# Vector-engine attention pipeline: combine, LayerNorm statistics and linear-attention normalisation split into finer stages and interleaved

A Trainium2 kernel in raw Bass, reviewed for correctness before it was run.

## The reference

~~~python
import numpy as np
import jax
import jax.numpy as jnp
def _softmax(x, axis=-1):
    return jax.nn.softmax(x, axis=axis)
def _gelu(x):
    return jax.nn.gelu(x, approximate=True)
def _silu(x):
    return jax.nn.silu(x)
def _sigmoid(x):
    return jax.nn.sigmoid(x)
def _layernorm(x, axis=-1, eps=1e-05):
    m = jnp.mean(x, axis=axis, keepdims=True)
    v = jnp.var(x, axis=axis, keepdims=True)
    return (x - m) / jnp.sqrt(v + eps)
def _scatter_add(tgt, idx, src, axis=0):
    return tgt.at[idx].add(src)
def _segment_sum(src, seg, n):
    return jax.ops.segment_sum(src, seg, n)
kernel_name = 'mk_macaron_d1_jaxref_r8_ae141d'
def setup_inputs(seed: int=0):
    np.random.seed(seed)
    _w = jnp.asarray
    def _L0_attn_setup():
        import jax, jax.numpy as jnp
        import numpy as np
        B, T, D, H, R = (4, 512, 128, 16, 32)
        DH = D // H
        key = jax.random.key(seed)
        ks = jax.random.split(key, 5)
        s = 0.02
        return {'x': jax.random.normal(ks[0], (B, T, D), dtype=jnp.float32), 'Wq': jax.random.normal(ks[1], (D, D), dtype=jnp.float32) * s, 'bq': jnp.zeros((D,), dtype=jnp.float32), 'Wd': jax.random.normal(ks[2], (D, R), dtype=jnp.float32) * s, 'bd': jnp.zeros((R,), dtype=jnp.float32), 'Wu': jax.random.normal(ks[3], (R, 2 * D), dtype=jnp.float32) * s, 'bu': jnp.zeros((2 * D,), dtype=jnp.float32), 'Wo': jax.random.normal(ks[4], (D, D), dtype=jnp.float32) * s, 'bo': jnp.zeros((D,), dtype=jnp.float32)}
    _L0_attn_in = _L0_attn_setup()
    def _L0_ffn_setup():
        import jax, jax.numpy as jnp
        import numpy as np
        D_MODEL = 128
        D_FF = 512
        NUM_EXPERTS = 8
        TOP_K = 2
        BATCH = 4
        SEQ = 256
        key = jax.random.key(seed)
        ks = jax.random.split(key, 8)
        s = 0.02
        x = jax.random.normal(ks[0], (BATCH, SEQ, D_MODEL), dtype=jnp.float32)
        router_w = jax.random.normal(ks[1], (D_MODEL, NUM_EXPERTS), dtype=jnp.float32) * s
        router_b = jnp.zeros((NUM_EXPERTS,), dtype=jnp.float32)
        W1 = jax.random.normal(ks[2], (NUM_EXPERTS, D_MODEL, D_FF), dtype=jnp.float32) * s
        b1 = jnp.zeros((NUM_EXPERTS, D_FF), dtype=jnp.float32)
        W2 = jax.random.normal(ks[3], (NUM_EXPERTS, D_FF, D_MODEL), dtype=jnp.float32) * s
        b2 = jnp.zeros((NUM_EXPERTS, D_MODEL), dtype=jnp.float32)
        return {'x': x, 'router_w': router_w, 'router_b': router_b, 'W1': W1, 'b1': b1, 'W2': W2, 'b2': b2}
    _L0_ffn_in = _L0_ffn_setup()
    _d = {'L0_attn_x': _L0_attn_in['x'], 'L0_attn_Wq': _L0_attn_in['Wq'], 'L0_attn_bq': _L0_attn_in['bq'], 'L0_attn_Wd': _L0_attn_in['Wd'], 'L0_attn_bd': _L0_attn_in['bd'], 'L0_attn_Wu': _L0_attn_in['Wu'], 'L0_attn_bu': _L0_attn_in['bu'], 'L0_attn_Wo': _L0_attn_in['Wo'], 'L0_attn_bo': _L0_attn_in['bo'], 'L0_ffn_router_w': _L0_ffn_in['router_w'], 'L0_ffn_router_b': _L0_ffn_in['router_b'], 'L0_ffn_W1': _L0_ffn_in['W1'], 'L0_ffn_b1': _L0_ffn_in['b1'], 'L0_ffn_W2': _L0_ffn_in['W2'], 'L0_ffn_b2': _L0_ffn_in['b2']}
    _x0 = _d['L0_attn_x']
    _d['L0_attn_x'] = jax.random.normal(jax.random.fold_in(jax.random.key(seed), 1), (16, 256, 128), dtype=_x0.dtype)
    del _x0
    return _d
def reference(L0_attn_x, L0_attn_Wq, L0_attn_bq, L0_attn_Wd, L0_attn_bd, L0_attn_Wu, L0_attn_bu, L0_attn_Wo, L0_attn_bo, L0_ffn_router_w, L0_ffn_router_b, L0_ffn_W1, L0_ffn_b1, L0_ffn_W2, L0_ffn_b2):
    def _L0_attn_ref(x, Wq, bq, Wd, bd, Wu, bu, Wo, bo):
        import jax, jax.numpy as jnp
        import numpy as np
        B, T, D, H, R = (4, 512, 128, 16, 32)
        DH = D // H
        b, t = (x.shape[0], x.shape[1])
        q = (x @ Wq + bq).reshape(b, t, H, DH)
        kv = ((x @ Wd + bd) @ Wu + bu).reshape(b, t, H, 2 * DH)
        k, v = (kv[..., :DH], kv[..., DH:])
        q = jax.nn.elu(q) + 1.0
        k = jax.nn.elu(k) + 1.0
        context = jnp.einsum('bthd,bthe->bhde', k, v)
        out = jnp.einsum('bthd,bhde->bthe', q, context)
        k_sum = k.sum(axis=1)
        z = 1.0 / (jnp.einsum('bthd,bhd->bth', q, k_sum) + 1e-06)
        out = out * z[..., None]
        return out.reshape(b, t, D) @ Wo + bo
    def _L0_ffn_ref(x, router_w, router_b, W1, b1, W2, b2):
        import jax, jax.numpy as jnp
        import numpy as np
        D_MODEL = 128
        D_FF = 512
        NUM_EXPERTS = 8
        TOP_K = 2
        BATCH = 4
        SEQ = 256
        logits = jnp.einsum('bsd,de->bse', x, router_w) + router_b
        topk_scores, topk_idx = jax.lax.top_k(logits, TOP_K)
        topk_gates = jax.nn.softmax(topk_scores, axis=-1)
        onehot = jax.nn.one_hot(topk_idx, NUM_EXPERTS, dtype=x.dtype)
        combine = jnp.einsum('bsk,bske->bse', topk_gates, onehot)
        combine_e = jnp.moveaxis(combine, -1, 0)
        def expert_step(acc, params):
            w1, bb1, w2, bb2, c = params
            h = jax.nn.relu(jnp.einsum('bsd,df->bsf', x, w1) + bb1)
            y = jnp.einsum('bsf,fd->bsd', h, w2) + bb2
            return (acc + y * c[..., None], None)
        out, _ = jax.lax.scan(expert_step, jnp.zeros_like(x), (W1, b1, W2, b2, combine_e))
        return out
    x = L0_attn_x
    x = x + 0.5 * _L0_ffn_ref(_layernorm(x, axis=-1), L0_ffn_router_w, L0_ffn_router_b, L0_ffn_W1, L0_ffn_b1, L0_ffn_W2, L0_ffn_b2)
    x = x + _L0_attn_ref(_layernorm(x, axis=-1), L0_attn_Wq, L0_attn_bq, L0_attn_Wd, L0_attn_bd, L0_attn_Wu, L0_attn_bu, L0_attn_Wo, L0_attn_bo)
    x = x + 0.5 * _L0_ffn_ref(_layernorm(x, axis=-1), L0_ffn_router_w, L0_ffn_router_b, L0_ffn_W1, L0_ffn_b1, L0_ffn_W2, L0_ffn_b2)
    return x
_drawn_inputs = setup_inputs
def setup_inputs(seed=0):
    import zlib
    import numpy as np
    out = dict(_drawn_inputs(seed))
    spreads = {'L0_attn_bq': (0.0, 2.0),
     'L0_attn_bd': (0.0, 0.8),
     'L0_attn_bu': (0.0, 0.314),
     'L0_attn_bo': (0.0, 0.1),
     'L0_ffn_router_b': (0.0, 0.1),
     'L0_ffn_b1': (0.0, 0.372),
     'L0_ffn_b2': (0.0, 0.1)}
    factors = {'L0_attn_Wq': 22.752, 'L0_attn_Wd': 8.0, 'L0_attn_Wu': 8.0}
    for name, (base, spread) in spreads.items():
        noise = np.random.default_rng([zlib.crc32(name.encode()), seed]).standard_normal(out[name].shape)
        drawn = base * np.exp(spread * noise) if base else spread * noise
        out[name] = jnp.asarray(drawn.astype(out[name].dtype))
    for name, factor in factors.items():
        out[name] = (out[name] * factor).astype(out[name].dtype)
    return out
~~~

## The kernel before

This version passed the check below.

Parts that the change does not touch are left out, as marked.

~~~python
import concourse.bass as bass
from concourse import mybir
from contextlib import ExitStack
def build_macaron_block(nc, x, Wq, bq, Wd, bd, Wu, bu, Wo, bo, router_w, router_b, W1, b1, W2, b2, out):
    fp32, f32r, bf16, i32 = mybir.dt.float32, mybir.dt.float32r, mybir.dt.bfloat16, mybir.dt.int32
    ALU, ACT, AX = mybir.AluOpType, mybir.ActivationFunctionType, mybir.AxisListType
    P = 128
    B, TB, D = x.shape
    NTOK = B * TB
    T = NTOK // P
    PT = TB // P
    UNITS = B
    E, F = b1.shape
    K = 2
    FC = F // P
    R = Wd.shape[1]
    HD = 8
    H = D // HD
    UNROLL = 4
    TILES_MOST = (NTOK * K + E * (P - 1)) // P
    S = -(-TILES_MOST // (2 * UNROLL)) * 2 * UNROLL
    LAG = 7
    GB = YB = 4
    BIG = 3.0e38
    UP_AT, DOWN_AT = 1, 3
    GT = 4
    OB = 3
    OW = 8
    ROUNDS = T * K // OW
    BEHIND = 5
    x_rows = x.rearrange("b t d -> (b t) d")
    out_rows = out.rearrange("b t d -> (b t) d")
    xn_dram = nc.dram_tensor("normed_rows", (NTOK, D), fp32, kind="Internal").ap()
    y_dram = nc.dram_tensor("expert_rows", (NTOK * K, D), fp32, kind="Internal").ap()
    ctx = ExitStack()
    with ctx:
        def sb(name, shape, dt=fp32):
            return ctx.enter_context(nc.sbuf_tensor(name, shape, dt))
        def sem(name):
            return ctx.enter_context(nc.semaphore(name))
        X = sb("X", [P, T, D])
# ... lines 42 to 78 left out
        GROUPS = T // GT
# ... lines 80 to 83 left out
        LG = sb("LG", [P, T, E])
# ... lines 85 to 103 left out
        A = sb("A", [P, OB, OW, P], bf16)
# ... lines 105 to 115 left out
        YL = 4
# ... lines 117 to 125 left out
        bank = [ctx.enter_context(nc.psum_tensor(f"bank{i}", [P, 512], fp32)) for i in range(8)]
        s_x, s_w, s_wraw, s_bias = [sem(f"x_group_loaded{g}") for g in range(T // GT)], sem("small_weights"), [sem(f"W_part_loaded{c}") for c in range(4)], sem("biases")
        s_const = sem("constants")
        CONSTS, FIXED = 13, 5
# ... lines 130 to 168 left out
        def w_raw(c):
            return w_part(c, 1).bitcast(fp32)
        def pipeline(eng, count, unroll, buffers, stages):
            deepest = max(lag for lag, _ in stages)
            first = -(-(deepest + 2) // unroll) * unroll
# ... lines 174 to 187 left out
        def tile_pipeline(eng, load_up, load_down, stages):
# ... lines 189 to 193 left out
            def peeled(s):
                for lag, body in stages:
                    n = s - lag
                    if 0 <= n < S:
                        e = None
                        if (lag == UP_AT and load_up) or (lag == DOWN_AT and load_down):
                            table = eid_up if lag == UP_AT else eid_down
                            e, = experts_of(table, lag, slice(n + lag, n + lag + 1))
                        body(n, n % UNROLL, n // UNROLL, e)
            first = 2 * UNROLL
            for s in range(first):
                peeled(s)
            with eng.Fori(0, (S - first) // first) as i:
                for j in range(first):
                    if j % UNROLL == 0:
                        start = bass.ds(i * first + first + j, UNROLL)
                        ups = experts_of(eid_up, UP_AT, start) if load_up else None
                        downs = experts_of(eid_down, DOWN_AT, start) if load_down else None
                    for lag, body in stages:
                        n = first + j - lag
                        e = ups[j % UNROLL] if lag == UP_AT and load_up else downs[j % UNROLL] if lag == DOWN_AT and load_down else None
                        body(i * first + n, n % UNROLL, i * 2 + n // UNROLL, e)
            for s in range(S, S + max(lag for lag, _ in stages)):
                peeled(s)
        block = ctx.enter_context(nc.Block())
        @block.sync
        def _(sp):
# ... lines 221 to 231 left out
            for c in range(4):
                e0, e1 = (c % 2) * E // 2, (c % 2 + 1) * E // 2
                sp.dma_start(w_raw(c), W1[e0:e1, :, :].rearrange("e p f -> p e f") if c < 2 else
                             W2[e0:e1, :, :].rearrange("e (c p) d -> p (e c) d", p=P)).then_inc(s_wraw[c], 16)
            for g in range(1, GROUPS, 2):
# ... lines 237 to 244 left out
            def store_normed(u, r, q):
                wait(sp, norm["r"]["s_xn"], u + 1)
                sp.dma_start(xn_dram[bass.ds(u * (PT * P), PT * P), :].rearrange("(t p) d -> p t d", p=P),
                             norm["r"]["xn"][:, r % 2, :, :]).then_inc(s_xs[r % 2], 16)
            def load_y(layer, buffers):
                def body(u, r, q):
                    wait(sp, s_c1, (u + layer * UNITS - buffers + 1) * PT)
                    sp.dma_start(yb[:, r, :, :, :],
                                 y_dram[bass.ds(u * (PT * K * P), PT * K * P), :].rearrange("(t k p) d -> p t k d", p=P, k=K)
                                 ).then_inc(s_yl[r], 16)
                return body
            def all_scattered(layer):
                for b in range(YB):
                    wait(sp, s_s[b], 16 * (S // YB) * (layer + 1))
            all_scattered(0)
            pipeline(sp, UNITS, 2, 2, [(0, load_y(0, 2)), (7, store_normed)])
            all_scattered(1)
            def store_out(u, r, q):
                wait(sp, s_c1, (u + UNITS + 1) * PT)
                sp.dma_start(out_rows[bass.ds(u * (PT * P), PT * P), :].rearrange("(t p) d -> p t d", p=P),
                             X[:, bass.ds(u * PT, PT), :]).then_inc(s_out, 16)
            pipeline(sp, UNITS, YL, YL, [(0, load_y(1, YL)), (3, store_out)])
            sp.wait_ge(s_out, 16 * UNITS)
        @block.gpsimd
        def _(po):
            G = nc.gpsimd
# ... lines 271 to 282 left out
            G.affine_select(out=head_mask[:, :, :], in_=head_mask[:, :, :], compare_op=ALU.is_ge, fill=0.0, base=0,
                            pattern=[[-HD, H], [0, HD]], channel_multiplier=1).then_inc(s_cz, 1)
            po.wait_ge(s_cz, 6)
            G.affine_select(out=head_mask[:, :, :], in_=head_mask[:, :, :], compare_op=ALU.is_gt, fill=0.0, base=HD,
                            pattern=[[HD, H], [0, HD]], channel_multiplier=-1).then_inc(s_const, 1)
            G.affine_select(out=head_of[:, :], in_=head_of[:, :], compare_op=ALU.is_ge, fill=0.0, base=0,
                            pattern=[[-HD, H]], channel_multiplier=1).then_inc(s_cz, 1)
            po.wait_ge(s_cz, 7)
            G.affine_select(out=head_of[:, :], in_=head_of[:, :], compare_op=ALU.is_gt, fill=0.0, base=HD,
                            pattern=[[HD, H]], channel_multiplier=-1).then_inc(s_const, 1)
            G.memset(ones_bf[:, :], 1.0).then_inc(s_const, 1)
            G.memset(ones_e[:, :], 1.0).then_inc(s_const, 1)
# ... lines 295 to 306 left out
            def rstd(n):
                N = norm[n]
                def body(u, r, q):
                    mv = N["mv"][:, r, :, :]
                    wait(po, N["s_mv"], u + 1)
                    wait(po, N["s_xn"], u - 1)
                    G.tensor_tensor(N["ve"][:, r, :], mv[:, :, 1], eps[:, 0:PT], ALU.add).then_inc(N["s_ve"], 1)
                    G.tensor_tensor(N["nm"][:, r, :], mv[:, :, 0], minus_one[:, 0:PT], ALU.mult)
                    wait(po, N["s_ve"], u + 1)
                    G.tensor_tensor(N["rs"][:, r, :], N["ve"][:, r, :], minus_half[:, 0:PT], ALU.pow).then_inc(N["s_pw"], 1)
                    wait(po, N["s_pw"], u + 1)
                    G.tensor_tensor(N["shift"][:, r, :], N["nm"][:, r, :], N["rs"][:, r, :], ALU.mult).then_inc(N["s_rs"], 1)
                return body
            def x_plus_bo(u, r, q):
                po.wait_ge(s_const, CONSTS)
                wait(po, s_c1, (u + 1) * PT)
                wait(po, s_x2, u - 1)
                G.tensor_tensor(xb[:, r, :, :], X[:, bass.ds(u * PT, PT), :], bo_all[:, :].unsqueeze(1).to_broadcast([P, PT, D]), ALU.add).then_inc(s_xb, 1)
            for g in range(GROUPS):
                t = slice(g * GT, (g + 1) * GT)
                po.wait_ge(s_mv0, g + 1)
                G.tensor_tensor(ve0[:, t], mv0[:, t, 1], eps[:, :], ALU.add).then_inc(s_ve0, 1)
                G.tensor_tensor(nm0[:, t], mv0[:, t, 0], minus_one[:, :], ALU.mult)
                po.wait_ge(s_ve0, g + 1)
                G.tensor_tensor(rs0[:, t], ve0[:, t], minus_half[:, :], ALU.pow).then_inc(s_pw0, 1)
                po.wait_ge(s_pw0, g + 1)
                G.tensor_tensor(shift0[:, t], nm0[:, t], rs0[:, t], ALU.mult).then_inc(s_rs0, 1)
            for c in (2, 3):
                po.wait_ge(s_wh, c + 1)
                G.tensor_tensor(w_part(c, 1), w_raw(c), w_part(c, 0), ALU.subtract).then_inc(s_split[1], 1)
            def destinations(layer):
                def body(c, r):
                    wait(po, s_oh, layer * ROUNDS + c + 1)
                    G.tensor_tensor(Hp[:, r, :, 1, :], Hh[:, r, :, :],
                                    dest[:, :, :].rearrange("p t k -> p (t k)")[:, c * OW:(c + 1) * OW].unsqueeze(2).to_broadcast([P, OW, S]),
                                    ALU.mult).then_inc(s_hd, 1)
                for c in range(ROUNDS):
                    body(c, c % OB)
            for layer in range(2):
                if layer == 1:
                    po.wait_ge(s_w, 160)
                    pipeline(po, UNITS, 4, 2, [(3, x_plus_bo), (0, rstd("a")), (4, rstd("r"))])
                destinations(layer)
                po.wait_ge(s_idx, layer + 1)
                if layer == 0:
                    po.wait_ge(s_xs0, 16 * GROUPS // 2)
                else:
                    for b in range(2):
                        po.wait_ge(s_xs[b], 16 * (UNITS // 2))
                for n in range(S + LAG):
                    if n < S:
                        wait(po, s_gT, layer * S + n - GB + 1)
                        G.indirect_dma_start(out=xg[:, n % GB, :], out_offset=None, in_=xn_dram,
                                             in_offset=bass.IndirectOffsetOnAxis(ap=idx_in[:, n:n + 1], axis=0),
                                             bounds_check=NTOK - 1, oob_is_err=False).then_inc(s_g[n % GB], 16)
                    m = n - LAG
                    if m >= 0:
                        po.wait_ge(s_y, layer * S + m + 1)
                        G.indirect_dma_start(out=y_dram, out_offset=bass.IndirectOffsetOnAxis(ap=idx_out[:, m:m + 1], axis=0),
                                             in_=yt[:, m % YB, :], in_offset=None,
                                             bounds_check=K * NTOK - 1, oob_is_err=False).then_inc(s_s[m % YB], 16)
        @block.scalar
        def _(act):
            A_ = nc.scalar
            def copy_xT(n):
                N = norm[n]
                def body(u, r, q):
                    wait(act, N["s_tp"], u + 1)
                    wait(act, N["s_use"], u - 1)
                    A_.activation(N["xT"][:, r, :], bank[0][:, 0:PT * P], ACT.Copy).then_inc(N["s_xT"], 1)
                return body
            def normalise(n):
                N = norm[n]
                def body(u, r, q):
                    act.wait_ge(s_const, CONSTS)
                    wait(act, N["s_rs"], u + 1)
                    wait(act, N["s_tp"], u - 1)
                    if n == "r":
                        wait(act, s_xs[r], 16 * q)
                    for j in range(PT):
                        last = A_.activation(N["xn"][:, r, j, :], X[:, bass.ds(u * PT + j, 1), :].rearrange("p a d -> p (a d)"),
                                             ACT.Identity, scale=N["rs"][:, r, j:j + 1], bias=N["shift"][:, r, j:j + 1])
                    last.then_inc(N["s_xn"], 1)
                return body
            def first_copy_xT(g):
                act.wait_ge(s_tp0, g + 1)
# ... lines 393 to 410 left out
            def payloads(layer):
                def body(c, r):
                    wait(act, s_oh, layer * ROUNDS + c + 1)
                    A_.activation(Hp[:, r, :, 0, :], Hh[:, r, :, :], ACT.Copy, scale=part[:, 0:1]).then_inc(s_hp, 1)
                for c in range(ROUNDS):
                    body(c, c % OB)
            def gates(layer):
                act.wait_ge(s_dm, layer + 1)
# ... lines 419 to 450 left out
            act.wait_ge(s_fix, FIXED)
            pipeline(act, UNITS, 4, 2, [(1, copy_xT("a")), (2, k_v), (BEHIND, normalise("r")), (1, q_c), (BEHIND, copy_xT("r")),
                                     (0, normalise("a")), (3, out_T)])
            gates(1)
# ... lines 455 to 457 left out
        def _(pe):
            M = nc.tensor
            def transpose_x(n):
                N = norm[n]
                def body(u, r, q):
                    wait(pe, N["s_xn"], u + 1)
                    if n == "a":
                        wait(pe, norm["r"]["s_xT"], u - BEHIND + 1)
                    else:
                        wait(pe, norm["a"]["s_xT"], min(u + BEHIND, UNITS) if isinstance(u, int) else u + BEHIND)
                    for j in range(PT):
                        last = M.transpose(bank[0][:, j * P:(j + 1) * P], N["xn"][:, r, j, :], ident[:, :])
                    last.then_inc(N["s_tp"], 1)
                return body
            def logits(u, r, q):
                wait(pe, norm["r"]["s_xT"], u + 1)
                for j in range(PT):
                    last = M.matmul(bank[7][:, bass.ds(u * (PT * E) + j * E, E)], norm["r"]["xT"][:, r, j * P:(j + 1) * P], rw[:, :],
                                    start=True, stop=True)
                last.then_inc(s_pl, 1)
# ... lines 478 to 483 left out
            def slots(layer):
# ... lines 485 to 487 left out
                M.matmul(bank[1][:, 0:T * E], below[:, :], m, start=True, stop=True).then_inc(s_rank, 1)
                def body(c, r):
                    wait(pe, s_hp, layer * ROUNDS + c + 1)
                    wait(pe, s_hd, layer * ROUNDS + c + 1)
                    for j in range(OW):
                        first = c == 0 and j == 0
                        final = c == ROUNDS - 1 and j == OW - 1
                        last = M.matmul(bank[2][:, 0:2 * S], A[:, r, j, :], Hp[:, r, j, :, :].rearrange("p a s -> p (a s)"),
                                        start=first, stop=final, skip_group_check=True)
                    last.then_inc(s_acc, 1)
                for c in range(ROUNDS):
                    body(c, c % OB)
            def experts(layer):
                base = layer * S
# ... lines 502 to 505 left out
                def up(n, r, q, e):
                    o = bank[2 + r % 2][:, :]
                    w = W1p[:, :, :, :].rearrange("p e a f -> p (e a f)")
                    wait(pe, s_xl, base + n + 1)
                    M.matmul(o, xh[:, r % 2, :], w[:, bass.ds(e * (2 * F), F)], start=True, stop=False)
                    M.matmul(o, xl[:, r % 2, :], w[:, bass.ds(e * (2 * F), F)], start=False, stop=False)
                    M.matmul(o, xh[:, r % 2, :], w[:, bass.ds(e * (2 * F) + F, F)], start=False, stop=True).then_inc(s_up, 1)
                def transpose_hidden(n, r, q, e):
                    wait(pe, s_hb, base + n + 1)
# ... lines 515 to 517 left out
                def down(n, r, q, e):
# ... lines 519 to 522 left out
                    for c in range(FC):
                        wc = w[:, bass.ds(e * (2 * F) + c * 2 * D, 2 * D)]
                        M.matmul(o, hh[:, r % 2, c * P:(c + 1) * P], wc, start=(c == 0), stop=False)
                        last = M.matmul(o, hl[:, r % 2, c * P:(c + 1) * P], wc, start=False, stop=(c == FC - 1))
# ... lines 527 to 545 left out
            def q_c(u, r, q):
                N = norm["a"]
# ... lines 548 to 551 left out
            def k_v(u, r, q):
# ... lines 553 to 557 left out
                last.then_inc(s_kv, 1)
            def context(u, r, q):
                wait(pe, s_k, u + 1)
                wait(pe, s_cx, 2 * u)
                for j in range(PT):
                    last = M.matmul(bank[4][:, 0:D + 1], kk[:, r, j, :], v1[:, r, j, :], start=(j == 0), stop=(j == PT - 1))
                last.then_inc(s_cp, 1)
            def out_z(u, r, q):
                wait(pe, s_q, u + 1)
                wait(pe, s_cx, 2 * (u + 1))
                wait(pe, s_on, u)
                for j in range(PT):
                    last = M.matmul(bank[5][:, j * (D + H):(j + 1) * (D + H)], qT[:, r, j * P:(j + 1) * P], cx[:, r, :],
                                    start=True, stop=True)
                last.then_inc(s_oz, 1)
            def transpose_out(u, r, q):
                wait(pe, s_on, u + 1)
                wait(pe, s_oT, u)
                for j in range(PT):
                    last = M.transpose(bank[6][:, j * P:(j + 1) * P], on[:, r, j, :], ident[:, :])
                last.then_inc(s_oTp, 1)
            def project(u, r, q):
                wait(pe, s_oT, u + 1)
                wait(pe, s_x2, u)
                for j in range(PT):
                    last = M.matmul(bank[1][:, j * D:(j + 1) * D], oT[:, r, j * P:(j + 1) * P], wo[:, :],
                                    start=True, stop=True)
                last.then_inc(s_pr, 1)
            pe.wait_ge(s_wu, 1)
            pe.wait_ge(s_fix, FIXED)
            pe.wait_ge(s_lg, 1)
            pipeline(pe, UNITS, 4, 2, [(3, out_z), (1, q_c), (4, project), (2, context), (BEHIND, transpose_x("r")), (3, transpose_out),
                                    (1, k_v), (BEHIND, logits), (0, transpose_x("a"))])
            slots(1)
            experts(1)
        @block.vector
        def _(dv):
            V = nc.vector
            def settled():
                dv.wait_ge(s_const, CONSTS)
            def statistics(n):
                N = norm[n]
                def body(u, r, q):
                    settled()
                    if n == "a":
                        wait(dv, s_c1, (u + 1) * PT)
                    else:
                        wait(dv, s_x2, u + 1)
                    for j in range(PT):
                        last = V.bn_stats(N["st"][:, r, j, :], X[:, bass.ds(u * PT + j, 1), :].rearrange("p a d -> p (a d)"))
                    last.then_inc(N["s_st"], 1)
                    settled()
                    wait(dv, N["s_st"], u + 1)
                    for j in range(PT):
                        last = V.bn_aggr(N["mv"][:, r, j, :], N["st"][:, r, j, :])
                    last.then_inc(N["s_mv"], 1)
                return body
            done = [0]
            def then(ins):
                done[0] += 1
                ins.then_inc(s_rt, 1)
                dv.wait_ge(s_rt, done[0])
            def over_e(a):
                return a.unsqueeze(2).to_broadcast([P, T, E])
            def over_t(a):
                return a.unsqueeze(1).to_broadcast([P, T, E])
            def route(layer):
                lg = LG[:, :, :]
                if layer == 0:
                    dv.wait_ge(s_pl0, GROUPS)
                else:
                    dv.wait_ge(s_pl, UNITS)
                V.tensor_tensor(lg, bank[7][:, 0:T * E].rearrange("p (t e) -> p t e", e=E), over_t(rb[:, :]), ALU.add).then_inc(s_lg, 1)
                dv.wait_ge(s_lg, layer + 1)
                then(V.tensor_reduce(m1[:, :], lg, AX.X, ALU.max))
                then(V.tensor_tensor(wa[:, :, :], lg, over_e(m1[:, :]), ALU.is_equal))
                then(V.tensor_tensor(wb[:, :, :], wa[:, :, :], over_t(order[:, :]), ALU.mult))
                then(V.tensor_reduce(r12[:, 0, :], wb[:, :, :], AX.X, ALU.max))
                then(V.tensor_tensor(oh1[:, :, :], over_e(r12[:, 0, :]), over_t(order[:, :]), ALU.is_equal))
                then(V.scalar_tensor_tensor(wb[:, :, :], oh1[:, :, :], -BIG, lg, ALU.mult, ALU.add))
                then(V.tensor_reduce(m2[:, :], wb[:, :, :], AX.X, ALU.max))
                V.tensor_tensor(dm[:, :], m2[:, :], m1[:, :], ALU.subtract).then_inc(s_dm, 1)
                then(V.tensor_tensor(wa[:, :, :], wb[:, :, :], over_e(m2[:, :]), ALU.is_equal))
                then(V.tensor_tensor(wc[:, :, :], wa[:, :, :], over_t(order[:, :]), ALU.mult))
                then(V.tensor_reduce(r12[:, 1, :], wc[:, :, :], AX.X, ALU.max))
                then(V.tensor_tensor(oh2[:, :, :], over_e(r12[:, 1, :]), over_t(order[:, :]), ALU.is_equal))
                V.tensor_tensor(mask[:, :, :], oh1[:, :, :], oh2[:, :, :], ALU.add).then_inc(s_mask, 1)
                dv.wait_ge(s_rank, layer + 1)
                ct = cnt[:, :].rearrange("p (e t) -> p e t", e=E)
                then(V.tensor_copy(ct, bank[0][:, 0:T * E].rearrange("p (t e) -> p e t", e=E)))
                then(V.tensor_tensor_scan(cum[:, :], carry[:, :, :].rearrange("p e t -> p (e t)"), cnt[:, :], 0.0, ALU.mult, ALU.add))
                cu = cum[:, :].rearrange("p (e t) -> p e t", e=E)
                then(V.tensor_scalar(padded[:, :], cu[:, :, T - 1], float(P - 1), None, ALU.add))
                then(V.tensor_scalar(tiles_i[:, :], padded[:, :], 7, None, ALU.logical_shift_right))
                then(V.tensor_copy(tiles_e[:, :], tiles_i[:, :]))
                then(V.tensor_tensor_scan(tend[:, :], ones_e[:, :], tiles_e[:, :], 0.0, ALU.mult, ALU.add))
                then(V.tensor_tensor(tstart[:, :], tend[:, :], tiles_e[:, :], ALU.subtract))
                then(V.tensor_tensor(wc[:, :, :].rearrange("p t e -> p (t e)"), cum[:, :], cnt[:, :], ALU.subtract))
                before = wc[:, :, :].rearrange("p t e -> p (t e)").rearrange("p (e t) -> p e t", e=E)
                then(V.scalar_tensor_tensor(off[:, :, :], tstart[:, :].unsqueeze(2).to_broadcast([P, E, T]), float(P), before,
                                            ALU.mult, ALU.add))
                then(V.tensor_tensor(pos[:, :, :], bank[1][:, 0:T * E].rearrange("p (t e) -> p t e", e=E),
                                     off[:, :, :].rearrange("p e t -> p t e"), ALU.add))
                then(V.tensor_tensor(picked[:, :, :, :], oh12[:, :, :, :], pos[:, :, :].unsqueeze(1).to_broadcast([P, K, T, E]), ALU.mult))
                then(V.tensor_reduce(slot_f[:, :, :], picked[:, :, :, :], AX.X, ALU.add))
                then(V.tensor_copy(slot_i[:, :].rearrange("p (t k) -> p k t", k=K), slot_f[:, :, :]))
                V.tensor_scalar(hi_i[:, :], slot_i[:, :], 7, None, ALU.logical_shift_right)
                then(V.tensor_scalar(lo_i[:, :], slot_i[:, :], P - 1, None, ALU.bitwise_and))
                V.tensor_copy(hi_f[:, :], hi_i[:, :])
                then(V.tensor_copy(lo_f[:, :], lo_i[:, :]))
                def onehots(c, r):
                    def wide(a, width):
                        return a[:, c * OW:(c + 1) * OW].unsqueeze(2).to_broadcast([P, OW, width])
                    wait(dv, s_acc, layer * ROUNDS + c - OB + 1)
                    V.tensor_tensor(A[:, r, :, :], iota_lo[:, :].unsqueeze(1).to_broadcast([P, OW, P]), wide(lo_f, P), ALU.is_equal)
                    V.tensor_tensor(Hh[:, r, :, :], iota_hi[:, :].unsqueeze(1).to_broadcast([P, OW, S]), wide(hi_f, S), ALU.is_equal).then_inc(s_oh, 1)
                for c in range(ROUNDS):
                    onehots(c, c % OB)
                then(V.tensor_tensor(cmp_s[:, :, :], tend[:, :].unsqueeze(1).to_broadcast([P, S, E]),
                                     iota_s[:, :].unsqueeze(2).to_broadcast([P, S, E]), ALU.is_le))
                then(V.tensor_reduce(eid_f[:, :], cmp_s[:, :, :], AX.X, ALU.add))
                for table, at in ((eid_up, UP_AT), (eid_down, DOWN_AT)):
                    V.tensor_scalar(table[:, at:at + S], eid_f[:, :], float(E - 1), None, ALU.min).then_inc(s_eid, 1)
                dv.wait_ge(s_acc, (layer + 1) * ROUNDS)
                then(V.tensor_scalar(tok_f[:, :], bank[2][:, S:2 * S], float(T * K), float(P), ALU.add, ALU.mult))
                then(V.tensor_tensor(idx_out[:, :], bank[2][:, 0:S], tok_f[:, :], ALU.add))
                V.tensor_scalar(idx_part[:, :], idx_out[:, :], P - 1, None, ALU.bitwise_and)
                then(V.tensor_scalar(idx_tile[:, :], idx_out[:, :], 1, NTOK - P, ALU.logical_shift_right, ALU.bitwise_and))
                V.tensor_tensor(idx_in[:, :], idx_tile[:, :], idx_part[:, :], ALU.add).then_inc(s_idx, 1)
                dv.wait_ge(s_ex, layer + 1)
                then(V.tensor_scalar(den[:, :], ex[:, :], 1.0, None, ALU.add))
                then(V.reciprocal(rden[:, :], den[:, :]))
                then(V.tensor_scalar(gate[:, 0, :], rden[:, :], 0.5, None, ALU.mult))
                then(V.tensor_tensor(gate[:, 1, :], ex[:, :], gate[:, 0, :], ALU.mult))
            def experts(layer):
                base = layer * S
                dv.wait_ge(s_eid, 2 * (layer + 1))
                dv.wait_ge(s_bias, 32)
                def x_low(n, r, q, e):
                    wait(dv, s_xh, base + n + 1)
                    V.tensor_tensor(xl[:, r % 2, :], bank[r % 2][:, 0:P], xh[:, r % 2, :], ALU.subtract).then_inc(s_xl, 1)
                def bias(n, r, q, e):
                    wait(dv, s_up, base + n + 1)
                    V.tensor_tensor(hb[:, r % 2, :], bank[2 + r % 2][:, :], b1_all[:, bass.ds(e * F, F)], ALU.add).then_inc(s_hb, 1)
                def h_low(n, r, q, e):
                    wait(dv, s_hh, base + n + 1)
                    V.scalar_tensor_tensor(hl[:, r % 2, :], bank[4 + r % 2][:, :], 0.0, hh[:, r % 2, :], ALU.max, ALU.subtract).then_inc(s_hl, 1)
                def y_first(n, r, q, e):
                    wait(dv, s_dn, base + n + 1)
                    V.tensor_tensor(y_high[:, r % 2, :], bank[6 + r % 2][:, 0:D], b2_all[:, bass.ds(e * D, D)], ALU.add).then_inc(s_yh, 1)
                def y(n, r, q, e):
                    wait(dv, s_yh, base + n + 1)
                    wait(dv, s_s[r % YB], 16 * (q + layer * (S // YB)))
                    V.tensor_tensor(yt[:, r % YB, :], bank[6 + r % 2][:, D:2 * D], y_high[:, r % 2, :], ALU.add).then_inc(s_y, 1)
                tile_pipeline(dv, True, True, [(0, x_low), (UP_AT, bias), (4, y), (2, h_low), (DOWN_AT, y_first)])
            def combine(layer):
                def body(u, r, q):
                    before = UNITS // 2 if layer == 1 and r < 2 else 0
                    wait(dv, s_yl[r], 16 * (q + before + 1))
                    if layer == 0:
                        wait(dv, norm["a"]["s_rs"], u - 1)
                    for k, s in enumerate((s_c0, s_c1)):
                        for j in range(PT):
                            xt = X[:, bass.ds(u * PT + j, 1), :].rearrange("p a d -> p (a d)")
                            V.scalar_tensor_tensor(xt, yb[:, r, j, k, :], gate[:, k, bass.ds(u * PT + j, 1)], xt, ALU.mult, ALU.add).then_inc(s, 1)
                        if k == 0:
                            wait(dv, s, (u + layer * UNITS + 1) * PT)
                return body
            V.memset(cT[R:R + 1, :, :], 1.0).then_inc(s_fix, 1)
            dv.wait_ge(s_const, CONSTS)
            for c in range(GROUPS + 1):
                if c < GROUPS:
                    dv.wait_ge(s_x[c], 16)
                    for t in range(c * GT, (c + 1) * GT):
                        last = V.bn_stats(st0[:, t, :], X[:, t, :])
                    last.then_inc(s_st0, 1)
                    dv.wait_ge(s_st0, c + 1)
                    for t in range(c * GT, (c + 1) * GT):
                        last = V.bn_aggr(mv0[:, t, :], st0[:, t, :])
                    last.then_inc(s_mv0, 1)
                if c > 0:
                    dv.wait_ge(s_pw0, c)
                    for t in range((c - 1) * GT + 1, c * GT, 2):
                        last = V.tensor_scalar(XN0[:, t, :], X[:, t, :], mv0[:, t, 0:1], rs0[:, t:t + 1], ALU.subtract, ALU.mult)
                    last.then_inc(s_xn0[1], 1)
            for c in (0, 1):
                dv.wait_ge(s_wh, c + 1)
                V.tensor_tensor(w_part(c, 1), w_raw(c), w_part(c, 0), ALU.subtract).then_inc(s_split[0], 1)
            dv.wait_ge(s_w, 160)
            route(0)
            wv = wu_raw[:, :].rearrange("r (h s d) -> r s h d", s=2, d=HD)
            for s in range(2):
                last = V.tensor_copy(wu[:, s, :].rearrange("r (h d) -> r h d", d=HD), wv[:, s, :, :])
            last.then_inc(s_wu, 1)
            experts(0)
            def q_(u, r, q):
                wait(dv, s_qe, u + 1)
                wait(dv, s_oz, u - 1)
                V.scalar_tensor_tensor(qT[:, r % 2, :], qe[:, r % 2, :], 1.0, qr[:, r % 2, :], ALU.min, ALU.add).then_inc(s_q, 1)
            def k_(u, r, q):
                wait(dv, s_ke, u + 1)
                wait(dv, s_cp, u - 1)
                V.scalar_tensor_tensor(kk[:, r % 2, :, :], ke[:, r % 2, :, :], 1.0, kr[:, r % 2, :, :], ALU.min, ALU.add).then_inc(s_k, 1)
            def context(u, r, q):
                wait(dv, s_cp, u + 1)
                wait(dv, s_oz, u - 1)
                V.tensor_tensor(cx[:, r % 2, 0:D], bank[4][:, 0:D], head_mask[:, :, :].rearrange("p h d -> p (h d)"), ALU.mult).then_inc(s_cx, 1)
                V.tensor_scalar(cx[:, r % 2, D:D + H], head_of[:, :], bank[4][:, D:D + 1], None, ALU.mult).then_inc(s_cx, 1)
            def out_z(u, r, q):
                r = r % 2
                o = bank[5][:, 0:PT * (D + H)].rearrange("p (t n) -> p t n", t=PT)
                wait(dv, s_oz, u + 1)
                V.tensor_scalar(zz[:, r, :, :], o[:, :, D:D + H], 1e-6, None, ALU.add).then_inc(s_zz, 1)
                wait(dv, s_zz, u + 1)
                V.reciprocal(rz[:, r, :, :], zz[:, r, :, :]).then_inc(s_rz, 1)
                wait(dv, s_rz, u + 1)
                wait(dv, s_oTp, u - 1)
                for j in range(PT):
                    last = V.tensor_tensor(on[:, r, j, :].rearrange("p (h e) -> p h e", e=HD), o[:, j, 0:D].rearrange("p (h e) -> p h e", e=HD),
                                           rz[:, r, j, :].unsqueeze(2).to_broadcast([P, H, HD]), ALU.mult)
                last.then_inc(s_on, 1)
            def add_attention(u, r, q):
                xt = X[:, bass.ds(u * PT, PT), :]
                wait(dv, s_pr, u + 1)
                wait(dv, s_xb, u + 1)
                wait(dv, norm["r"]["s_rs"], u - 1)
                V.tensor_tensor(xt, bank[1][:, 0:PT * D].rearrange("p (t d) -> p t d", d=D), xb[:, r, :, :], ALU.add).then_inc(s_x2, 1)
            pipeline(dv, UNITS, 4, 2, [(0, combine(0)), (0, statistics("a")), (2, k_), (3, out_z), (4, add_attention), (1, q_),
                                    (4, statistics("r")), (2, context)])
            route(1)
            experts(1)
            pipeline(dv, UNITS, YL, YL, [(0, combine(1))])
_INS = ['L0_attn_x', 'L0_attn_Wq', 'L0_attn_bq', 'L0_attn_Wd', 'L0_attn_bd', 'L0_attn_Wu', 'L0_attn_bu', 'L0_attn_Wo',
        'L0_attn_bo', 'L0_ffn_router_w', 'L0_ffn_router_b', 'L0_ffn_W1', 'L0_ffn_b1', 'L0_ffn_W2', 'L0_ffn_b2']
def kernel(**inputs):
    import numpy as _np
    import concourse.bacc as _bacc
    from concourse import mybir as _mybir
    from concourse.bass_utils import run_bass_kernel_spmd as _run
    nc = _bacc.Bacc("TRN2", target_bir_lowering=False, num_devices=1)
    arrays, args = {}, []
    for name in _INS:
        a = _np.ascontiguousarray(inputs[name])
        arrays[f"in_{name}_dram"] = a
        args.append(nc.dram_tensor(f"in_{name}_dram", a.shape, _mybir.dt.from_np(a.dtype), kind="ExternalInput").ap())
    shape = tuple(inputs['L0_attn_x'].shape)
    args.append(nc.dram_tensor("out_0_dram", shape, _mybir.dt.float32, kind="ExternalOutput").ap())
    build_macaron_block(nc, *args)
    r = _run(nc, [arrays], core_ids=[0])
    return r.results[0]["out_0_dram"]
~~~

## The change

The Vector engine's steady loop held several bodies that issued an instruction and then waited at once for its own result: the two combine passes, bn_stats then bn_aggr, and add-epsilon, reciprocal, multiply. The change cuts each body into separate stages and places independent work between them, so that the semaphore a stage waits on has usually been raised already. It also merges the PT per-tile multiplies of the attention output into one instruction over all tiles of the unit. The arithmetic, the buffers and the counts per unit are meant to stay as they were.

~~~diff
--- before.py
+++ after.py
@@ -605,8 +605,12 @@
                         wait(dv, s_x2, u + 1)
                     for j in range(PT):
                         last = V.bn_stats(N["st"][:, r, j, :], X[:, bass.ds(u * PT + j, 1), :].rearrange("p a d -> p (a d)"))
                     last.then_inc(N["s_st"], 1)
+                return body
+            def aggregate(n):
+                N = norm[n]
+                def body(u, r, q):
                     settled()
                     wait(dv, N["s_st"], u + 1)
                     for j in range(PT):
                         last = V.bn_aggr(N["mv"][:, r, j, :], N["st"][:, r, j, :])
@@ -709,20 +713,20 @@
                     wait(dv, s_yh, base + n + 1)
                     wait(dv, s_s[r % YB], 16 * (q + layer * (S // YB)))
                     V.tensor_tensor(yt[:, r % YB, :], bank[6 + r % 2][:, D:2 * D], y_high[:, r % 2, :], ALU.add).then_inc(s_y, 1)
                 tile_pipeline(dv, True, True, [(0, x_low), (UP_AT, bias), (4, y), (2, h_low), (DOWN_AT, y_first)])
-            def combine(layer):
+            def combine(layer, k):
                 def body(u, r, q):
-                    before = UNITS // 2 if layer == 1 and r < 2 else 0
-                    wait(dv, s_yl[r], 16 * (q + before + 1))
-                    if layer == 0:
-                        wait(dv, norm["a"]["s_rs"], u - 1)
-                    for k, s in enumerate((s_c0, s_c1)):
-                        for j in range(PT):
-                            xt = X[:, bass.ds(u * PT + j, 1), :].rearrange("p a d -> p (a d)")
-                            V.scalar_tensor_tensor(xt, yb[:, r, j, k, :], gate[:, k, bass.ds(u * PT + j, 1)], xt, ALU.mult, ALU.add).then_inc(s, 1)
-                        if k == 0:
-                            wait(dv, s, (u + layer * UNITS + 1) * PT)
+                    if k == 0:
+                        before = UNITS // 2 if layer == 1 and r < 2 else 0
+                        wait(dv, s_yl[r], 16 * (q + before + 1))
+                        if layer == 0:
+                            wait(dv, norm["a"]["s_rs"], u - 1)
+                    else:
+                        wait(dv, s_c0, (u + layer * UNITS + 1) * PT)
+                    for j in range(PT):
+                        xt = X[:, bass.ds(u * PT + j, 1), :].rearrange("p a d -> p (a d)")
+                        V.scalar_tensor_tensor(xt, yb[:, r, j, k, :], gate[:, k, bass.ds(u * PT + j, 1)], xt, ALU.mult, ALU.add).then_inc((s_c0, s_c1)[k], 1)
                 return body
             V.memset(cT[R:R + 1, :, :], 1.0).then_inc(s_fix, 1)
             dv.wait_ge(s_const, CONSTS)
             for c in range(GROUPS + 1):
@@ -762,32 +766,32 @@
                 wait(dv, s_cp, u + 1)
                 wait(dv, s_oz, u - 1)
                 V.tensor_tensor(cx[:, r % 2, 0:D], bank[4][:, 0:D], head_mask[:, :, :].rearrange("p h d -> p (h d)"), ALU.mult).then_inc(s_cx, 1)
                 V.tensor_scalar(cx[:, r % 2, D:D + H], head_of[:, :], bank[4][:, D:D + 1], None, ALU.mult).then_inc(s_cx, 1)
-            def out_z(u, r, q):
-                r = r % 2
-                o = bank[5][:, 0:PT * (D + H)].rearrange("p (t n) -> p t n", t=PT)
+            oz = bank[5][:, 0:PT * (D + H)].rearrange("p (t n) -> p t n", t=PT)
+            def denominators(u, r, q):
                 wait(dv, s_oz, u + 1)
-                V.tensor_scalar(zz[:, r, :, :], o[:, :, D:D + H], 1e-6, None, ALU.add).then_inc(s_zz, 1)
+                V.tensor_scalar(zz[:, r, :, :], oz[:, :, D:D + H], 1e-6, None, ALU.add).then_inc(s_zz, 1)
+            def reciprocals(u, r, q):
                 wait(dv, s_zz, u + 1)
                 V.reciprocal(rz[:, r, :, :], zz[:, r, :, :]).then_inc(s_rz, 1)
+            def outputs(u, r, q):
                 wait(dv, s_rz, u + 1)
                 wait(dv, s_oTp, u - 1)
-                for j in range(PT):
-                    last = V.tensor_tensor(on[:, r, j, :].rearrange("p (h e) -> p h e", e=HD), o[:, j, 0:D].rearrange("p (h e) -> p h e", e=HD),
-                                           rz[:, r, j, :].unsqueeze(2).to_broadcast([P, H, HD]), ALU.mult)
-                last.then_inc(s_on, 1)
+                V.tensor_tensor(on[:, r, :, :].rearrange("p t (h e) -> p t h e", e=HD), oz[:, :, 0:D].rearrange("p t (h e) -> p t h e", e=HD),
+                                rz[:, r, :, :].unsqueeze(3).to_broadcast([P, PT, H, HD]), ALU.mult).then_inc(s_on, 1)
             def add_attention(u, r, q):
                 xt = X[:, bass.ds(u * PT, PT), :]
                 wait(dv, s_pr, u + 1)
                 wait(dv, s_xb, u + 1)
                 wait(dv, norm["r"]["s_rs"], u - 1)
                 V.tensor_tensor(xt, bank[1][:, 0:PT * D].rearrange("p (t d) -> p t d", d=D), xb[:, r, :, :], ALU.add).then_inc(s_x2, 1)
-            pipeline(dv, UNITS, 4, 2, [(0, combine(0)), (0, statistics("a")), (2, k_), (3, out_z), (4, add_attention), (1, q_),
-                                    (4, statistics("r")), (2, context)])
+            pipeline(dv, UNITS, 4, 2, [(0, combine(0, 0)), (2, k_), (0, combine(0, 1)), (3, denominators), (0, statistics("a")),
+                                       (3, reciprocals), (0, aggregate("a")), (3, outputs), (4, add_attention), (1, q_),
+                                       (4, statistics("r")), (2, context), (4, aggregate("r"))])
             route(1)
             experts(1)
-            pipeline(dv, UNITS, YL, YL, [(0, combine(1))])
+            pipeline(dv, UNITS, YL, YL, [(0, combine(1, 0)), (0, combine(1, 1))])
 _INS = ['L0_attn_x', 'L0_attn_Wq', 'L0_attn_bq', 'L0_attn_Wd', 'L0_attn_bd', 'L0_attn_Wu', 'L0_attn_bu', 'L0_attn_Wo',
         'L0_attn_bo', 'L0_ffn_router_w', 'L0_ffn_router_b', 'L0_ffn_W1', 'L0_ffn_b1', 'L0_ffn_W2', 'L0_ffn_b2']
 def kernel(**inputs):
     import numpy as _np
~~~

## The check

The check is the build for the chip, then a run in the instruction-level simulator with its race detector on. The run must end, and the outputs must be finite and agree with the reference within bounds. The ways it can end:

A. it passes
B. a data race: two accesses to the same memory (SBUF, PSUM or DRAM) that nothing orders, a PSUM bank conflict among them
C. a semaphore race: a wait that different increments can meet, or an increment or clear that is not ordered with a wait and can change what the wait sees
D. deadlock or hang: instructions wait on each other for ever, whether the build finds the cycle, the simulator stops, or the run times out
E. NaN or inf turns up in an output or on the way
F. wrong values: finite, but they differ from the reference by more than the check allows
G. a read of memory that was never written or still holds another tile's data, or an access out of bounds
H. the build refuses the kernel: no space, an operand or instruction that the hardware rules do not allow, or a check of the builder such as low-precision accumulation
I. the chip stops the program with an error

## The review, before the run

**Same-engine read after write.** The Trainium skill's page "VectorE: DVE Perf Modes" says program order alone does not make such a read safe, so each cut needs its wait.
- `combine(layer, 1)` waits `s_c0 >= (u + layer*UNITS + 1)*PT`. Pass 0 adds PT per unit and layer, so this matches, with a top value of 64.
- `statistics("a")` keeps `s_c1 >= (u+1)*PT`, and `statistics("r")` keeps `s_x2 >= u+1`.
- `aggregate` keeps `N["s_st"] >= u+1`.
- `reciprocals` waits `s_zz >= u+1` and `outputs` waits `s_rz >= u+1`. Each producer adds one per unit.

**Buffer reuse.**
- `yb[r]`: the `s_yl[r]` wait sits in pass 0, ahead of pass 1 on the same queue. The reload waits on `s_c1`, which only pass 1 raises, after its `s_c0` wait has closed pass 0's reads.
- `mv` and `st` of "a": `s_rs >= u-1` is still waited in pass 0, before statistics and aggregate of the same trip.
- `mv` and `st` of "r": `add_attention(u)` waits `s_rs >= u-1`, and both later stages follow it in the list.
- `zz[r]`: `reciprocals(u-2)` was closed by the `s_rz` wait in `outputs(u-2)`.
- `rz[r]`: `denominators(u)` waits `s_oz >= u+1`, and PE's `out_z(u)` waits `s_on >= u`, so `outputs(u-1)` and earlier have finished.
- `on[r]`: `s_oTp >= u-1` is kept.
- Bank 5: PE rewrites it only after `s_on >= u`. That increment now comes from the single multiply, after both bank 5 readers of the unit.

**Slot index.** Dropping `r = r % 2` is harmless. The call passes buffers = 2, and layer 0 already needs r in {0,1}: the layer-0 load fills only `s_yl[0]` and `s_yl[1]`, and `xb[:, r]` uses r bare.

**Deadlock.** This deserves the least trust, because `k_`, `denominators` and `reciprocals` now stand ahead of `aggregate("a")` in a trip. At Vector step s:
- `k_(s-2)` needs ACT `k_v(s-2)`, behind `copy_xT("a")(s-1)`. That needs PE `transpose_x("a")(s-1)`, then `normalise("a")(s-1)`, then `aggregate("a")(s-1)`, which ran in Vector step s-1. PE's step s-1 also needs `outputs(s-4)`, again from step s-1.
- `denominators(s-3)` needs PE `out_z(s-3)`, the first stage of PE step s. It wants `q_(s-3)`, `context(s-3)` and `outputs(s-4)`, all from Vector step s-1 or earlier.
- `outputs(s-3)` needs `transpose_out(s-5)`, from PE step s-2.
- `add_attention(s-4)` needs `project(s-4)` in PE step s, and so ACT `out_T(s-4)` from ACT step s-1.
- `context(s-2)` now precedes `aggregate("r")(s-4)`. PE `context(s-2)` wants `k_(s-2)`, earlier in this trip. The first user of `aggregate("r")(s-4)` on ACT is `normalise("r")` at step s+1.
- GpSimd `x_plus_bo(s-4)` wants `s_x2 >= s-5`, met by Vector step s-2.

No visible wait points forward. The drain steps 16 to 19 only drop stages.

**The merged multiply.** All operands have shape [P, PT, H, HD], three free dimensions. The skill page on DVE scalar operands gives this instruction three 3-D patterns, and the partition is encoded separately. `picked` already uses a [P, K, T, E] form. `oz` spans 2*(128+16) = 288 fp32 columns, inside one 512-column bank. Only one input is PSUM. `rz[:, r, :, :].unsqueeze(3)` broadcasts over `e`, so each head keeps its own divisor.

**Last loop.** `combine(1, 0)` and `combine(1, 1)` run back to back with r in 0..3, and the `before` term is unchanged. `store_out` still waits on `s_c1`.

**Numerics.** The operations and their order per element are the same.

What remains is the omitted PE and ACT waits around `q_c` and `k_v`. The change leaves them untouched, and `q_` keeps its place after `add_attention`.

Chances: A 92, B 2, C 1, D 2, E 0.5, F 1, G 0.5, H 1, I 0.
Forecast: A.

## The result

The version passed the check.

## Why

The version passed, and the version before it passed too. The engine code outside the Vector section is unchanged. What had to hold is therefore the new Vector order and the waits that moved with each piece.

**Combine.** The second pass reads and rewrites the X rows of the first pass on the same engine. Its order comes from `wait(dv, s_c0, (u + layer * UNITS + 1) * PT)`. With 16 units and PT = 2, layer 0 leaves `s_c0` at 32. The last wait of layer 1 is (15 + 16 + 1) * 2 = 64, which is also the total of all increments. Without the `layer * UNITS` term, every wait in layer 1 would be met at once by the 32 left over. The second pass would then have no order after the first.

**Statistics and aggregation.** `aggregate` carries `wait(dv, N["s_st"], u + 1)` with it, so the read of `st` follows its write. Reuse of `st` and `mv` two units later is closed by `s_rs >= u - 1`. That wait stands in pass 0 of `combine` for "a" and in `add_attention` for "r". Both come before the writers in the stage list.

**Attention output.** `zz` and `rz` are ordered by `s_zz` and `s_rz`, one increment per unit. PE's `out_z` waits `wait(pe, s_on, u)` before it overwrites bank 5. The increment of `s_on` hangs on the one merged multiply, which is the last reader of the bank. Had it been attached to `denominators`, PE's `transpose_out`, which waits on the same semaphore, could have read `on` before the multiply wrote it (not run). The rewrite of bank 5 would then have rested on the `s_cx` wait of `out_z`, since `context` of the next unit follows `outputs` in the Vector list.

**The merged multiply.** `unsqueeze(3)` puts the broadcast on the eight columns of a head, so every head keeps its own divisor. The operands have three free dimensions, which the build accepted.

**Deadlock.** In the Vector list, `denominators` at lag 3 stands before `outputs` and `context`. At step s it needs PE's `out_z(s-3)`. That needs `q_(s-3)` from Vector step s-2, and `context(s-3)` and `outputs(s-4)` from step s-1, so every dependence points backwards. At lag 2 it would need `out_z(s-2)`, which waits for `context(s-2)`. That stage comes later in the same Vector trip, so the Vector engine would wait on itself (not run).

`aggregate("r")` now ends the trip. It stood after `q_` before the change too, inside `statistics("r")`, and has moved from before `context` to after it. In the ACT list `normalise("r")` at lag 5 stands before `q_c` at lag 1. If ACT's `q_c` is what raises `s_qe`, as the names suggest, then `q_(s-1)` sits behind `normalise("r")(s-5)`. That needs `aggregate("r")(s-5)`, the last stage of Vector step s-1, so the chain closes with a single trip to spare. On that reading, at lag 5 in the same place, `aggregate("r")(s-5)` would stand behind `q_(s-1)` in one trip, and the two would wait for each other for ever (not run).

**Slot index.** Dropping `r = r % 2` is safe because the layer-0 call passes buffers = 2. A call with `YL` buffers would have indexed past two-slot tensors such as `on`, if they have two slots.

**Not settled.** The bodies of `pipeline`, of ACT's `q_c`, `k_v` and `out_T`, and of PE's `q_c` and `k_v` are left out in whole or in part. The two passes vouch for their waits; the visible lines do not. No time is shown, so whether the interleaving helps is open.

## On a chip

No chip run is shown, so the pass leaves open whether the new order is faster and whether results and completion hold under real engine timing. The Trainium skill's page "VectorE: DVE Perf Modes" reports stale same-engine reads on trn2 where no semaphore stands between writer and reader. Judged by the code, each pair that the change split has such a wait.

## The review in hindsight

The forecast was right. Two steps decided it. The first matched each new stage to its own wait, such as "`aggregate` keeps `N["s_st"] >= u+1`". The second walked the changed order at Vector step s and found no visible wait that points forward.

The review was right that "`q_` keeps its place after `add_attention`". In the old list `statistics("r")`, with the aggregation inside it, already stood after `q_`, so what `aggregate("r")` newly follows is `context`. The review names that step, and finds that the first user of `aggregate("r")(s-4)` on ACT is `normalise("r")` at step s+1. It does not walk the chain behind `q_` itself: the ACT list puts `normalise("r")` ahead of `q_c`, so `q_(s-1)` appears to depend on `aggregate("r")(s-5)`. The slack there is one trip, in the old order as in the new.

## What to carry to other kernels

When a body is cut into pipeline stages, match each stage's wait to the increment of its own producer, and include the offset left by earlier layers on the same semaphore. When stages are reordered inside a trip, follow each wait through the in-order queues of the other engines back to the stage it needs, and count the trips of slack. A stage moved later matters most to stages that used to follow it. When several instructions become one, check that the release semaphore still hangs on the last reader of the buffer.
